# First raw-Bass version of the whole adaLN block: causal attention with stacked bf16 score operands, gated recurrence, hand-written semaphores

A Trainium2 kernel in raw Bass, reviewed for correctness before it was run.

## The reference

~~~python
import numpy as np
import jax
import jax.numpy as jnp
def _softmax(x, axis=-1):
    return jax.nn.softmax(x, axis=axis)
def _gelu(x):
    return jax.nn.gelu(x, approximate=True)
def _silu(x):
    return jax.nn.silu(x)
def _sigmoid(x):
    return jax.nn.sigmoid(x)
def _layernorm(x, axis=-1, eps=1e-05):
    m = jnp.mean(x, axis=axis, keepdims=True)
    v = jnp.var(x, axis=axis, keepdims=True)
    return (x - m) / jnp.sqrt(v + eps)
def _scatter_add(tgt, idx, src, axis=0):
    return tgt.at[idx].add(src)
def _segment_sum(src, seg, n):
    return jax.ops.segment_sum(src, seg, n)
kernel_name = 'mk_adaln_d1_jaxref_r8_4ab6e0'
def setup_inputs(seed: int=0):
    np.random.seed(seed)
    _w = jnp.asarray
    def _L0_attn_setup():
        import jax, jax.numpy as jnp
        import numpy as np
        D_MODEL = 128
        NUM_HEADS = 16
        D_K = D_MODEL // NUM_HEADS
        BATCH, SEQ = (2, 256)
        key = jax.random.key(seed)
        k = jax.random.split(key, 5)
        std = np.sqrt(2.0 / (D_MODEL + D_MODEL)).astype(np.float32)
        return {'x': jax.random.normal(k[0], (BATCH, SEQ, D_MODEL), dtype=jnp.float32), 'WQ': jax.random.normal(k[1], (D_MODEL, D_MODEL), dtype=jnp.float32) * std, 'WK': jax.random.normal(k[2], (D_MODEL, D_MODEL), dtype=jnp.float32) * std, 'WV': jax.random.normal(k[3], (D_MODEL, D_MODEL), dtype=jnp.float32) * std, 'WO': jax.random.normal(k[4], (D_MODEL, D_MODEL), dtype=jnp.float32) * std}
    _L0_attn_in = _L0_attn_setup()
    def _L0_ffn_setup():
        import jax, jax.numpy as jnp
        import numpy as np
        from jax import lax
        T, B, I, M, O = (32, 64, 128, 128, 128)
        def _xavier(key, shape):
            fan_out, fan_in = shape
            limit = float(np.sqrt(6.0 / (fan_in + fan_out)))
            return jax.random.uniform(key, shape, jnp.float32, -limit, limit)
        key = jax.random.key(seed)
        ks = jax.random.split(key, 9)
        x = jax.random.normal(ks[0], (T, B, I), jnp.float32)
        return {'x': x, 'wf': _xavier(ks[1], (M, I)), 'uf': _xavier(ks[2], (M, M)), 'bf': jnp.zeros((M,), jnp.float32), 'wi': _xavier(ks[3], (M, I)), 'ui': _xavier(ks[4], (M, M)), 'bi': jnp.zeros((M,), jnp.float32), 'wc': _xavier(ks[5], (M, I)), 'uc': _xavier(ks[6], (M, M)), 'bc': jnp.zeros((M,), jnp.float32), 'wo': _xavier(ks[7], (O, I)), 'uo': _xavier(ks[8], (O, M)), 'bo': jnp.zeros((O,), jnp.float32), 'in_c': jnp.zeros((M,), jnp.float32)}
    _L0_ffn_in = _L0_ffn_setup()
    _L0_c = _w((lambda *s: np.random.randn(*s).astype(np.float32) * 0.05)(4, 128))
    _L0_wmod = _w((lambda *s: np.random.randn(*s).astype(np.float32) * 0.05)(128, 6 * 128) * 128 ** (-0.5))
    _d = {'L0_attn_x': _L0_attn_in['x'], 'L0_attn_WQ': _L0_attn_in['WQ'], 'L0_attn_WK': _L0_attn_in['WK'], 'L0_attn_WV': _L0_attn_in['WV'], 'L0_attn_WO': _L0_attn_in['WO'], 'L0_ffn_wf': _L0_ffn_in['wf'], 'L0_ffn_uf': _L0_ffn_in['uf'], 'L0_ffn_bf': _L0_ffn_in['bf'], 'L0_ffn_wi': _L0_ffn_in['wi'], 'L0_ffn_ui': _L0_ffn_in['ui'], 'L0_ffn_bi': _L0_ffn_in['bi'], 'L0_ffn_wc': _L0_ffn_in['wc'], 'L0_ffn_uc': _L0_ffn_in['uc'], 'L0_ffn_bc': _L0_ffn_in['bc'], 'L0_ffn_wo': _L0_ffn_in['wo'], 'L0_ffn_uo': _L0_ffn_in['uo'], 'L0_ffn_bo': _L0_ffn_in['bo'], 'L0_ffn_in_c': _L0_ffn_in['in_c'], 'L0_c': _L0_c, 'L0_wmod': _L0_wmod}
    _x0 = _d['L0_attn_x']
    _d['L0_attn_x'] = jax.random.normal(jax.random.fold_in(jax.random.key(seed), 1), (4, 512, 128), dtype=_x0.dtype)
    del _x0
    return _d
def reference(L0_attn_x, L0_attn_WQ, L0_attn_WK, L0_attn_WV, L0_attn_WO, L0_ffn_wf, L0_ffn_uf, L0_ffn_bf, L0_ffn_wi, L0_ffn_ui, L0_ffn_bi, L0_ffn_wc, L0_ffn_uc, L0_ffn_bc, L0_ffn_wo, L0_ffn_uo, L0_ffn_bo, L0_ffn_in_c, L0_c, L0_wmod):
    def _L0_attn_ref(x, WQ, WK, WV, WO):
        import jax, jax.numpy as jnp
        import numpy as np
        D_MODEL = 128
        NUM_HEADS = 16
        D_K = D_MODEL // NUM_HEADS
        BATCH, SEQ = (2, 256)
        B, S, E = x.shape
        mask = jnp.where(jnp.triu(jnp.ones((S, S), dtype=bool), k=1), -jnp.inf, 0.0).astype(x.dtype)
        def heads(W):
            return (x @ W).reshape(B, S, NUM_HEADS, D_K).transpose(0, 2, 1, 3)
        Q, K, V = (heads(WQ), heads(WK), heads(WV))
        score = jnp.einsum('bhqd,bhkd->bhqk', Q, K) / jnp.sqrt(jnp.asarray(D_K, x.dtype))
        score = score + mask
        score = score - jnp.max(score, axis=-1, keepdims=True)
        score = jnp.exp(score)
        score = score / jnp.sum(score, axis=-1, keepdims=True)
        out = jnp.einsum('bhqk,bhkd->bhqd', score, V)
        out = out.transpose(0, 2, 1, 3).reshape(B, S, E)
        return out @ WO
    def _L0_ffn_ref(x, wf, uf, bf, wi, ui, bi, wc, uc, bc, wo, uo, bo, in_c):
        import jax, jax.numpy as jnp
        import numpy as np
        from jax import lax
        T, B, I, M, O = (32, 64, 128, 128, 128)
        def _xavier(key, shape):
            fan_out, fan_in = shape
            limit = float(np.sqrt(6.0 / (fan_in + fan_out)))
            return jax.random.uniform(key, shape, jnp.float32, -limit, limit)
        batch = x.shape[1]
        c0 = jnp.broadcast_to(in_c, (batch, in_c.shape[0]))
        def step(c, xt):
            ft = jax.nn.sigmoid(xt @ wf.T + c @ uf.T + bf)
            it = jax.nn.sigmoid(xt @ wi.T + c @ ui.T + bi)
            gt = jnp.tanh(xt @ wc.T + c @ uc.T + bc)
            c = ft * c + it * gt
            return (c, None)
        c_final, _ = lax.scan(step, c0, x)
        h = jnp.tanh(jnp.einsum('tbi,oi->tbo', x, wo) + c_final @ uo.T + bo)
        return h
    x = L0_attn_x
    mod = (_silu(L0_c) @ L0_wmod).reshape(L0_c.shape[0], 6, 1, -1)
    sa, ca, ga, sb, cb, gb = (mod[:, 0], mod[:, 1], mod[:, 2], mod[:, 3], mod[:, 4], mod[:, 5])
    ga = (2 * (ga >= 0) - 1) * jnp.maximum(jnp.abs(ga), 0.25)
    gb = (2 * (gb >= 0) - 1) * jnp.maximum(jnp.abs(gb), 0.25)
    h = _layernorm(x, axis=-1) * (1 + ca) + sa
    x = x + ga * _L0_attn_ref(h, L0_attn_WQ, L0_attn_WK, L0_attn_WV, L0_attn_WO)
    h = _layernorm(x, axis=-1) * (1 + cb) + sb
    x = x + gb * _L0_ffn_ref(h, L0_ffn_wf, L0_ffn_uf, L0_ffn_bf, L0_ffn_wi, L0_ffn_ui, L0_ffn_bi, L0_ffn_wc, L0_ffn_uc, L0_ffn_bc, L0_ffn_wo, L0_ffn_uo, L0_ffn_bo, L0_ffn_in_c)
    return x
_drawn_inputs = setup_inputs
def setup_inputs(seed=0):
    import zlib
    import numpy as np
    out = dict(_drawn_inputs(seed))
    spreads = {'L0_ffn_bf': (0.0, 2.0),
     'L0_ffn_bi': (0.0, 2.0),
     'L0_ffn_bc': (0.0, 0.792),
     'L0_ffn_bo': (0.0, 0.495),
     'L0_ffn_in_c': (0.0, 0.8)}
    factors = {'L0_ffn_wf': 3.248, 'L0_ffn_uf': 6.904, 'L0_ffn_ui': 4.824}
    for name, (base, spread) in spreads.items():
        noise = np.random.default_rng([zlib.crc32(name.encode()), seed]).standard_normal(out[name].shape)
        drawn = base * np.exp(spread * noise) if base else spread * noise
        out[name] = jnp.asarray(drawn.astype(out[name].dtype))
    for name, factor in factors.items():
        out[name] = (out[name] * factor).astype(out[name].dtype)
    return out
~~~

## The kernel

A first version; none has passed the check yet.

The kernel runs the full adaLN block on one core as a software pipeline over sixteen groups of four heads. Row maxima come from one score pass. They are then fed back as three extra bf16 contraction rows, so a second, transposed pass yields shifted scores ready for Exp. Q and K are each split into three bf16 parts and stacked along the contraction axis to keep close to fp32 accuracy. Layer norms, projections, the output projection and the gated recurrence fill the gaps through two shared PSUM banks taken in one static order.

~~~python
from contextlib import ExitStack
import concourse.bass as bass
from concourse import mybir
F32 = mybir.dt.float32
BF16 = mybir.dt.bfloat16
ALU = mybir.AluOpType
ACT = mybir.ActivationFunctionType
AX_X = mybir.AxisListType.X
P = 128
B, S, D = 4, 512, 128
H = 16
DK = D // H
NT = S // P
HG = 4
GB = H // HG
G = B * GB
NBANK = 10
SCALE = float(DK) ** -0.5
EPS = 1e-5
MASKED = -3.0e38
Q_PART = (0, 0, 0, 1, 1, 2)
K_PART = (0, 1, 2, 0, 1, 0)
MAX_ROW = DK * len(Q_PART)
CW = 32
EXP_LAG, PV_LAG = 2, 3
def work_order():
    work = [(-5, 0, "rows", 0), (-5, 1, "mod", 0), (0, 5, "w_in", 0), (1, 2, "w_state", 0), (2, 3, "ga", 0)]
    for b in range(B):
        s = GB * b
        work += [(s - 4, 8, "ln1_stats", b), (s - 3, 1, "ln1_apply", b), (s - 3, 3, "lnT1", b)]
        work += [(s - 3, 5, "q", b), (s - 3, 7, "k", b), (s - 3, 8, "store_q", b), (s - 3, 9, "store_k", b)]
        work += [(s - 2, 0, "stack", b), (s - 1, 5, "v", b)]
        work += [(s + 7, 4, "attnT", b), (s + 7, 6, "wo", b), (s + 7, 7, "ln2_stats", b)]
        work += [(s + 8, 0, "ln2_apply", b), (s + 8, 1, "lnT2", b)]
        work += [(s + 8, 4, "gate_f", b), (s + 8, 6, "gate_i", b), (s + 8, 8, "gate_c", b)]
    for g in range(G):
        work += [(g + 1, 0, "max_parts", g), (g + 1, 3, "maxT", g), (g + 1, 5, "max_rows", g)]
        work += [(g + PV_LAG + 1, 1, "outT", g)]
    return sorted(work, key=lambda w: w[:2])
WORK = work_order()
SHARED = ("rows", "mod", "w_in", "w_state", "ga", "lnT1", "q", "k", "v", "maxT", "outT", "attnT", "wo", "lnT2",
          "gate_f", "gate_i", "gate_c")
SHARED_AT = {w[2:]: n for n, w in enumerate(w for w in WORK if w[2] in SHARED)}
NORMS = [(w[2][:3], w[3]) for w in WORK if w[2] in ("ln1_stats", "ln2_stats")]
STEPS = [(s, k) for s in range(WORK[0][0], WORK[-1][0] + 1) for k in range(NBANK)]
def work_at(s, k):
    return [w[2:] for w in WORK if w[:2] == (s, k)]
def exp_bank(k):
    pair, j = divmod(k, NBANK // 2)
    a, b = 2 * pair, 2 * pair + 1
    return ([(a, 0, 0, 512)], [(b, 0, 0, 512)], [(a, 1, 0, 384), (a, 3, 384, 128)],
            [(b, 1, 0, 384), (b, 3, 384, 128)], [(a, 2, 0, 256), (b, 2, 256, 256)])[j]
def max_bank(k):
    pair, j = divmod(k, NBANK // 2)
    a, b = 2 * pair, 2 * pair + 1
    return ([(a, 3, 0, 512)], [(b, 3, 0, 512)], [(a, 2, 0, 384), (a, 0, 384, 128)],
            [(b, 2, 0, 384), (b, 0, 384, 128)], [(a, 1, 0, 256), (b, 1, 256, 256)])[j]
def strip(h, j):
    return next((k, c0) for k in range(NBANK) for hh, jj, c0, _ in exp_bank(k) if (hh, jj) == (h, j))
def adaln_block(nc, x, WQ, WK, WV, WO, wf, uf, bf, wi, ui, bi, wc, uc, bc, wo, uo, bo, in_c, c, wmod, out):
    ctx = ExitStack()
    with ctx:
        def sb(name, shape, dt=F32):
            return ctx.enter_context(nc.sbuf_tensor(name, shape, dt))
        def sem(name):
            return ctx.enter_context(nc.semaphore(name))
        parts_dram = nc.dram_tensor("parts", [B, 2, 3, P, S], BF16, kind="Internal")
        x_sb = sb("x_sb", [P, B, NT, D])
        x2_sb = sb("x2_sb", [P, B, NT, D])
        w_qkv = sb("w_qkv", [P, 3, D])
        wo_sb = sb("wo_sb", [P, D])
        wo_gated = sb("wo_gated", [P, B, D])
        ffn_w = sb("ffn_w", [P, 8, D])
        ffn_wT = sb("ffn_wT", [P, 8, D])
        wmod_sb = sb("wmod_sb", [P, 6 * D])
        rows = sb("rows", [B + 5, D])
        cols = sb("cols", [P, B + 5])
        half_bias = sb("half_bias", [P, 2])
        silu_sb = sb("silu_sb", [P, 3, B])
        silu_wide = sb("silu_wide", [P, B, P])
        mod = sb("mod", [P, 6, B])
        gb_sb = sb("gb_sb", [P, 3, B])
        ga_sb = sb("ga_sb", [P, 3, B * D])
        ident = sb("ident", [P, P])
        ident_b = sb("ident_b", [P, P], BF16)
        mask2 = sb("mask2", [P, 2, P], BF16)
        m_half = sb("m_half", [P, NT])
        stats = sb("stats", [P, 2, NT, 6])
        meanvar = sb("meanvar", [P, 2, NT, 2])
        rstd = sb("rstd", [P, 2, 2, NT])
        z_sb = sb("z_sb", [P, 2, NT, D])
        hT = sb("hT", [P, S])
        h2T = sb("h2T", [P, B, S])
        rem = sb("rem", [P, 2, S])
        parts = sb("parts_sb", [P, 2, 3, S], BF16)
        Qst = sb("Qst", [P, 2, H, S], BF16)
        Kst = sb("Kst", [P, 2, H, S], BF16)
        Vst = sb("Vst", [P, 2, NT, H, CW])
        negm = sb("negm", [P, 2, HG, NT])
        mrest = sb("mrest", [P, HG * NT])
        mparts = sb("mparts", [P, 2, 3, HG * NT], BF16)
        mrow = sb("mrow", [3 * HG * NT, 2, P], BF16)
        Pr = sb("Pr", [P, 2, NBANK, 512])
        oT = sb("oT", [P, 2, S])
        recip = sb("recip", [P, NT * HG])
        attn = sb("attn", [P, NT, D])
        attnT = sb("attnT", [P, S])
        gates = sb("gates", [P, 3, S])
        fc = sb("fc", [P, S])
        ig = sb("ig", [P, S])
        state2 = sb("state2", [P, S])
        h_out, hg = Pr[:, 0, 0:B], Pr[:, 0, B:2 * B]
        y_sb = Pr[:, 1, 0:B].rearrange("p b (i d) -> p b i d", i=NT)
        def bank(name):
            return ctx.enter_context(nc.psum_tensor(name, [P, 512], F32))
        ps_max = [bank(f"ps_max{n}") for n in range(3)]
        ps_exp = [bank(f"ps_exp{n}") for n in range(2)]
        ps_out = bank("ps_out")
        ps_shared = [bank(f"ps_shared{n}") for n in range(2)]
        ps_h = [ps_max[0], ps_max[1], ps_max[2], ps_out]
        ps_y = [ps_exp[0], ps_exp[1], ps_shared[0], ps_shared[1]]
        x_in = [sem(f"x_in{b}") for b in range(B)]
        rows_in, wmod_in, w_in, ffnw_in, wo_in = (sem(n) for n in ("rows_in", "wmod_in", "w_in", "ffnw_in", "wo_in"))
        ident_made, consts_made, stacks_clear, v_ones = (sem(n) for n in ("ident_made", "consts_made", "stacks_clear", "v_ones"))
        shared_filled = sem("shared_filled")
        shared_drained = [sem("shared_drained0"), sem("shared_drained1")]
        max_filled, max_drained = sem("max_filled"), sem("max_drained")
        exp_filled, exp_drained = sem("exp_filled"), sem("exp_drained")
        masked = sem("masked")
        out_filled, out_drained = sem("out_filled"), sem("out_drained")
        max_split, mrow_stored = sem("max_split"), [sem("mrow_in0"), sem("mrow_in1")]
        parts_hi, parts_mid, parts_lo = sem("parts_hi"), sem("parts_mid"), sem("parts_lo")
        parts_out = [sem("parts_out_q"), sem("parts_out_k")]
        stack_in = [sem("stack_in0"), sem("stack_in1")]
        ln_stats, ln_rstd, ln_z = sem("ln_stats"), sem("ln_rstd"), sem("ln_z")
        silu_tanh, silu_ready, mod_ready = sem("silu_tanh"), sem("silu_ready"), sem("mod_ready")
        wo_ready, wide_ready = sem("wo_ready"), sem("wide_ready")
        state_ready = sem("state_ready")
        h_filled, h_ready, hg_ready, y_filled, y_ready, y_out = (sem(n) for n in ("h_filled", "h_ready", "hg_ready", "y_filled", "y_ready", "y_out"))
        dve_step, pool_step, act_step = sem("dve_step"), sem("pool_step"), sem("act_step")
        def wait_filled(eng, kind, n):
            eng.wait_ge(shared_filled, SHARED_AT[kind, n] + 1)
        def shared_bank(kind, n):
            return ps_shared[SHARED_AT[kind, n] % 2]
        def drained_by(kind, n):
            return shared_drained[SHARED_AT[kind, n] % 2]
        def wait_drained(eng, kind, n):
            eng.wait_ge(drained_by(kind, n), SHARED_AT[kind, n] // 2 + 1)
        def stacks_loaded(b):
            return 16 * (12 * (b // 2 + 1) + b // 2)
        block = ctx.enter_context(nc.Block())
        @block.sync
        def _(sp):
            sp.dma_start(x_sb[:, 0], x[0].rearrange("(i p) d -> p i d", p=P)).then_inc(x_in[0], 16)
            sp.dma_start(wmod_sb[:], wmod[:, :]).then_inc(wmod_in, 16)
            for n, w in enumerate((WQ, WK, WV)):
                sp.dma_start(w_qkv[:, n], w[:, :]).then_inc(w_in, 16)
            for b in range(1, B):
                sp.dma_start(x_sb[:, b], x[b].rearrange("(i p) d -> p i d", p=P)).then_inc(x_in[b], 16)
            for s, k in STEPS:
                for kind, n in work_at(s, k):
                    if kind in ("store_q", "store_k"):
                        op = "qk".index(kind[-1])
                        sp.wait_ge(parts_lo, 2 * n + op + 1)
                        sp.dma_start(parts_dram[n, op].rearrange("t p s -> p t s"), parts[:, op]).then_inc(parts_out[op], 16)
                    elif kind == "stack":
                        if n < 2:
                            sp.wait_ge(stacks_clear, n + 1)
                        else:
                            sp.wait_ge(exp_filled, NBANK * GB * (n - 1))
                            sp.dma_start(Qst[MAX_ROW:MAX_ROW + 3, n % 2], Qst[96:99, n % 2]).then_inc(stack_in[n % 2], 16)
                        for op, (stack, part) in enumerate(((Qst, Q_PART), (Kst, K_PART))):
                            sp.wait_ge(parts_out[op], 16 * (n + 1))
                            for t, p in enumerate(part):
                                sp.dma_start(stack[DK * t:DK * (t + 1), n % 2],
                                             parts_dram[n, op, p].rearrange("(h d) s -> d h s", d=DK)).then_inc(stack_in[n % 2], 16)
                        if n == 0:
                            for i, w in enumerate((wf, wi, wc, wo, uf, ui, uc, uo)):
                                sp.dma_start(ffn_w[:, i], w[:, :]).then_inc(ffnw_in, 16)
                            sp.dma_start(wo_sb[:], WO[:, :]).then_inc(wo_in, 16)
                    elif kind == "max_rows":
                        wait_drained(sp, "maxT", n)
                        if n >= 2:
                            sp.wait_ge(mrow_stored[n % 2], 16 * (n // 2))
                        b, h = n // GB, HG * (n % GB)
                        sp.dma_start(Qst[MAX_ROW:MAX_ROW + 3, b % 2, h:h + HG, :], mrow[:, n % 2]).then_inc(mrow_stored[n % 2], 16)
            for b in range(B):
                sp.wait_ge(y_ready, b + 1)
                sp.dma_start(out[b].rearrange("(i p) d -> p i d", p=P), y_sb[:, b]).then_inc(y_out, 16)
            sp.wait_ge(y_out, 16 * B)
        @block.gpsimd
        def _(pool):
            steps = [0]
            def link(ins):
                steps[0] += 1
                ins.then_inc(pool_step, 1)
                pool.wait_ge(pool_step, steps[0])
            link(nc.gpsimd.memset(ident[:], 0.0))
            nc.gpsimd.affine_select(out=ident[:], in_=ident[:], compare_op=ALU.not_equal, fill=1.0, base=0,
                                    pattern=[[-1, P]], channel_multiplier=1).then_inc(ident_made, 1)
            nc.gpsimd.memset(m_half[:], -0.5)
            link(nc.gpsimd.memset(mask2[:], 0.0))
            pool.wait_ge(ident_made, 1)
            nc.gpsimd.tensor_copy(ident_b[:], ident[:])
            nc.gpsimd.affine_select(out=mask2[:], in_=mask2[:], compare_op=ALU.is_ge, fill=MASKED, base=0,
                                    pattern=[[0, 2], [-1, P]], channel_multiplier=1).then_inc(consts_made, 1)
            nc.gpsimd.memset(Qst[:, 0].rearrange("p h s -> p (h s)").bitcast(F32), 0.0)
            nc.gpsimd.memset(Kst[:, 0], 1.0).then_inc(stacks_clear, 1)
            for s, k in STEPS:
                for kind, n in work_at(s, k):
                    if kind in ("ln1_stats", "ln2_stats"):
                        m = NORMS.index((kind[:3], n))
                        pool.wait_ge(ln_stats, m + 1)
                        link(nc.gpsimd.tensor_scalar(rstd[:, m % 2, 0], meanvar[:, m % 2, :, 1], EPS, None, ALU.add))
                        nc.gpsimd.tensor_tensor(out=rstd[:, m % 2, 1], in0=rstd[:, m % 2, 0], in1=m_half[:],
                                                op=ALU.pow).then_inc(ln_rstd, 1)
                    elif kind in ("q", "k"):
                        op = "qk".index(kind)
                        pool.wait_ge(parts_mid, 2 * n + op + 1)
                        nc.gpsimd.tensor_tensor(out=parts[:, op, 2], in0=rem[:, op], in1=parts[:, op, 1],
                                                op=ALU.subtract).then_inc(parts_lo, 1)
                        if (kind, n) == ("k", 0):
                            nc.gpsimd.memset(Vst[:], 0.0)
                            link(nc.gpsimd.memset(Qst[:, 1].rearrange("p h s -> p (h s)").bitcast(F32), 0.0))
                            nc.gpsimd.memset(Vst[:, :, :, :, DK:DK + 1], 1.0).then_inc(v_ones, 1)
                            nc.gpsimd.memset(Kst[:, 1], 1.0).then_inc(stacks_clear, 1)
                    elif kind == "max_parts":
                        pool.wait_ge(max_drained, NBANK * (n + 1))
                        if n >= 2:
                            wait_filled(pool, "maxT", n - 2)
                        m, mp = negm[:, n % 2].rearrange("p h i -> p (h i)"), mparts[:, n % 2]
                        link(nc.gpsimd.tensor_copy(mp[:, 0], m))
                        link(nc.gpsimd.tensor_tensor(out=mrest[:], in0=m, in1=mp[:, 0], op=ALU.subtract))
                        link(nc.gpsimd.tensor_copy(mp[:, 1], mrest[:]))
                        nc.gpsimd.tensor_tensor(out=mp[:, 2], in0=mrest[:], in1=mp[:, 1], op=ALU.subtract).then_inc(max_split, 1)
                g = s - EXP_LAG
                if k % 5 == 4 and 0 <= g < G:
                    pool.wait_ge(exp_drained, NBANK * g + k + 1)
                    first = Pr[:, g % 2, k - 4:k]
                    for blocks in (first[:, :, 0:P], first[:, 2:4, 384:512],
                                   Pr[:, g % 2, k].rearrange("p (h q) -> p h q", h=2)[:, :, 0:P]):
                        last = nc.gpsimd.affine_select(out=blocks, in_=blocks, compare_op=ALU.is_ge, fill=0.0, base=0,
                                                       pattern=[[0, blocks.shape[1]], [1, P]], channel_multiplier=-1)
                    last.then_inc(masked, 1)
        @block.scalar
        def _(act):
            for n, v in enumerate((bf, bi, bc, bo, in_c)):
                act.dma_start(rows[B + n:B + n + 1, :], v.rearrange("(a n) -> a n", a=1)).then_inc(rows_in, 16)
            act.dma_start(rows[0:B, :], c[:, :]).then_inc(rows_in, 16)
            for s, k in STEPS:
                for kind, n in work_at(s, k):
                    if kind not in SHARED or kind in ("mod", "ga", "outT", "wo"):
                        continue
                    src, done = shared_bank(kind, n), drained_by(kind, n)
                    wait_filled(act, kind, n)
                    if kind == "rows":
                        nc.scalar.activation(cols[:], src[:, 0:B + 5], ACT.Copy).then_inc(done, 1)
                        wait_drained(act, kind, n)
                        nc.scalar.activation(silu_sb[:, 0], cols[:, 0:B], ACT.Tanh, scale=0.5).then_inc(silu_tanh, 1)
                        nc.scalar.activation(half_bias[:], cols[:, B:B + 2], ACT.Copy, scale=0.5).then_inc(act_step, 1)
                    elif kind == "w_in":
                        nc.scalar.activation(ffn_wT[:, 0:4].rearrange("p n m -> p (n m)"), src[:], ACT.Copy).then_inc(done, 1)
                    elif kind == "w_state":
                        nc.scalar.activation(ffn_wT[:, 4:8].rearrange("p n m -> p (n m)"), src[:], ACT.Copy, scale=0.5).then_inc(done, 1)
                    elif kind == "lnT1":
                        act.wait_ge(mod_ready, 1)
                        if n:
                            wait_filled(act, "v", n - 1)
                        nc.scalar.activation(hT[:], src[:], ACT.Identity, scale=mod[:, 1, n:n + 1],
                                             bias=mod[:, 0, n:n + 1]).then_inc(done, 1)
                    elif kind in ("q", "k"):
                        op = "qk".index(kind)
                        if n:
                            act.wait_ge(parts_out[op], 16 * n)
                        nc.scalar.activation(parts[:, op, 0], src[:], ACT.Copy).then_inc(parts_hi, 1)
                    elif kind == "v":
                        act.wait_ge(v_ones, 1)
                        if n >= 2:
                            act.wait_ge(out_filled, GB * (n - 1))
                        nc.scalar.activation(Vst[:, n % 2, :, :, 0:DK], src[:].rearrange("p (i h d) -> p i h d", i=NT, d=DK),
                                             ACT.Copy).then_inc(done, 1)
                    elif kind == "maxT":
                        if n >= 2:
                            act.wait_ge(mrow_stored[n % 2], 16 * (n // 2))
                        nc.scalar.activation(mrow[:, n % 2], src[0:3 * HG * NT, 0:P // 2].bitcast(BF16), ACT.Copy).then_inc(done, 1)
                    elif kind == "attnT":
                        if n:
                            wait_filled(act, "wo", n - 1)
                        nc.scalar.activation(attnT[:], src[:], ACT.Copy).then_inc(done, 1)
                    elif kind == "lnT2":
                        nc.scalar.activation(h2T[:, n], src[:], ACT.Identity, scale=mod[:, 4, n:n + 1],
                                             bias=mod[:, 3, n:n + 1]).then_inc(done, 1)
                    else:
                        i = "fic".index(kind[-1])
                        if (kind, n) == ("gate_f", 0):
                            act.wait_ge(act_step, 1)
                        act.wait_ge(state_ready, n + 1)
                        nc.scalar.activation(gates[:, i], src[:], ACT.Tanh, scale=1.0 if kind == "gate_c" else 0.5,
                                             bias=cols[:, B + 2:B + 3] if kind == "gate_c" else half_bias[:, i:i + 1]).then_inc(done, 1)
                g = s - EXP_LAG
                if 0 <= g < G:
                    if k == 0 and g >= 2:
                        act.wait_ge(out_filled, g - 1)
                    act.wait_ge(exp_filled, NBANK * g + k + 1)
                    nc.scalar.activation(Pr[:, g % 2, k], ps_exp[(NBANK * g + k) % 2][:], ACT.Exp, scale=SCALE).then_inc(exp_drained, 1)
                g = s - PV_LAG
                if k == 8 and 0 <= g < G:
                    act.wait_ge(out_filled, g + 1)
                    if g >= 2:
                        wait_filled(act, "outT", g - 2)
                    nc.scalar.activation(oT[:, g % 2], ps_out[:], ACT.Copy).then_inc(out_drained, 1)
            for t in range(B):
                act.wait_ge(h_filled, t + 1)
                nc.scalar.activation(h_out[:, t], ps_h[t][:], ACT.Tanh, bias=cols[:, B + 3:B + 4]).then_inc(h_ready, 1)
        @block.vector
        def _(dve):
            steps = [0]
            def link(ins):
                steps[0] += 1
                ins.then_inc(dve_step, 1)
                dve.wait_ge(dve_step, steps[0])
            def signed_floor(out_, gate, sign, magnitude):
                link(nc.vector.tensor_scalar(sign, gate, 0.0, 2.0, ALU.is_ge, ALU.mult))
                link(nc.vector.scalar_tensor_tensor(out=magnitude, in0=gate, scalar=-1.0, in1=gate, op0=ALU.mult, op1=ALU.max))
                link(nc.vector.tensor_scalar(magnitude, magnitude, 0.25, None, ALU.max))
                link(nc.vector.scalar_tensor_tensor(out=out_, in0=sign, scalar=1.0, in1=magnitude, op0=ALU.subtract, op1=ALU.mult))
            for s, k in STEPS:
                for kind, n in work_at(s, k):
                    if kind in ("mod", "ga", "wo", "outT"):
                        wait_filled(dve, kind, n)
                        src, done = shared_bank(kind, n), drained_by(kind, n)
                    if kind == "rows":
                        dve.wait_ge(silu_tanh, 1)
                        link(nc.vector.scalar_tensor_tensor(out=silu_sb[:, 1], in0=silu_sb[:, 0], scalar=1.0, in1=cols[:, 0:B],
                                                            op0=ALU.add, op1=ALU.mult))
                        nc.vector.tensor_scalar(silu_sb[:, 2], silu_sb[:, 1], 0.5, None, ALU.mult).then_inc(silu_ready, 1)
                    elif kind == "mod":
                        nc.vector.tensor_copy(mod[:].rearrange("p m b -> p (m b)"), src[:, 0:6 * B]).then_inc(done, 1)
                        wait_drained(dve, kind, n)
                        for m in (1, 4):
                            last = nc.vector.tensor_scalar(mod[:, m], mod[:, m], 1.0, None, ALU.add)
                        last.then_inc(mod_ready, 1)
                        signed_floor(gb_sb[:, 2], mod[:, 5], gb_sb[:, 0], gb_sb[:, 1])
                        dve.wait_ge(silu_ready, 1)
                        for b in range(B):
                            last = nc.vector.tensor_copy(silu_wide[:, b], silu_sb[:, 2, b:b + 1].broadcast_to([P, P]))
                        last.then_inc(wide_ready, 1)
                        link(nc.vector.memset(state2[:], 0.0))
                        nc.vector.tensor_scalar(state2[:], state2[:], cols[:, B + 4:B + 5], 2.0, ALU.add, ALU.mult).then_inc(state_ready, 1)
                    elif kind == "ga":
                        nc.vector.tensor_copy(ga_sb[:, 0], src[:]).then_inc(done, 1)
                        wait_drained(dve, kind, n)
                        signed_floor(ga_sb[:, 0], ga_sb[:, 0], ga_sb[:, 1], ga_sb[:, 2])
                        dve.wait_ge(wo_in, 16)
                        for b in range(B):
                            last = nc.vector.tensor_tensor(out=wo_gated[:, b], in0=wo_sb[:], in1=ga_sb[:, 0, b * D:(b + 1) * D], op=ALU.mult)
                        last.then_inc(wo_ready, 1)
                    elif kind in ("ln1_stats", "ln2_stats"):
                        m = NORMS.index((kind[:3], n))
                        if kind == "ln1_stats":
                            dve.wait_ge(x_in[n], 16)
                            src = x_sb[:, n]
                        else:
                            wait_drained(dve, "wo", n)
                            src = x2_sb[:, n]
                        if m >= 2:
                            dve.wait_ge(ln_rstd, m - 1)
                        for i in range(NT):
                            last = nc.vector.bn_stats(stats[:, m % 2, i], src[:, i])
                        link(last)
                        for i in range(NT):
                            last = nc.vector.bn_aggr(meanvar[:, m % 2, i], stats[:, m % 2, i])
                        last.then_inc(ln_stats, 1)
                    elif kind in ("ln1_apply", "ln2_apply"):
                        m = NORMS.index((kind[:3], n))
                        src = x_sb[:, n] if kind == "ln1_apply" else x2_sb[:, n]
                        dve.wait_ge(ln_rstd, m + 1)
                        if m >= 2:
                            wait_filled(dve, "lnT" + NORMS[m - 2][0][-1], NORMS[m - 2][1])
                        for i in range(NT):
                            last = nc.vector.tensor_scalar(z_sb[:, m % 2, i], src[:, i], meanvar[:, m % 2, i, 0:1],
                                                           rstd[:, m % 2, 1, i:i + 1], ALU.subtract, ALU.mult)
                        last.then_inc(ln_z, 1)
                    elif kind in ("q", "k"):
                        op = "qk".index(kind)
                        dve.wait_ge(parts_hi, 2 * n + op + 1)
                        nc.vector.tensor_tensor(out=rem[:, op], in0=shared_bank(kind, n)[:], in1=parts[:, op, 0],
                                                op=ALU.subtract).then_inc(drained_by(kind, n), 1)
                        wait_drained(dve, kind, n)
                        nc.vector.tensor_copy(parts[:, op, 1], rem[:, op]).then_inc(parts_mid, 1)
                    elif kind == "outT":
                        t = src[:].rearrange("p (i c v) -> p i c v", i=NT, v=CW)
                        if n and n % GB == 0:
                            wait_filled(dve, "attnT", n // GB - 1)
                        r = recip[:].rearrange("p (i c) -> p i c", i=NT)
                        link(nc.vector.reciprocal(r, t[:, :, :, DK]))
                        h = HG * DK * (n % GB)
                        nc.vector.tensor_tensor(out=attn[:, :, h:h + HG * DK].rearrange("p i (c v) -> p i c v", v=DK),
                                                in0=t[:, :, :, 0:DK], in1=r.unsqueeze(3).broadcast_to([P, NT, HG, DK]),
                                                op=ALU.mult).then_inc(done, 1)
                    elif kind == "wo":
                        nc.vector.tensor_tensor(out=x2_sb[:, n].rearrange("p i d -> p (i d)"), in0=src[:],
                                                in1=x_sb[:, n].rearrange("p i d -> p (i d)"), op=ALU.add).then_inc(done, 1)
                    elif kind == "gate_c":
                        for name in ("gate_f", "gate_i", "gate_c"):
                            wait_drained(dve, name, n)
                        nc.vector.scalar_tensor_tensor(out=fc[:], in0=gates[:, 0], scalar=1.0, in1=state2[:], op0=ALU.add, op1=ALU.mult)
                        link(nc.vector.scalar_tensor_tensor(out=ig[:], in0=gates[:, 1], scalar=1.0, in1=gates[:, 2], op0=ALU.add, op1=ALU.mult))
                        nc.vector.scalar_tensor_tensor(out=state2[:], in0=fc[:], scalar=0.5, in1=ig[:], op0=ALU.mult, op1=ALU.add).then_inc(state_ready, 1)
                if 0 <= s < G:
                    g = s
                    if k == 0 and g >= 2:
                        dve.wait_ge(max_split, g - 1)
                    dve.wait_ge(max_filled, NBANK * g + k + 1)
                    pb = ps_max[(NBANK * g + k) % 3]
                    m = negm[:, g % 2]
                    tiles = max_bank(k)
                    if tiles[0][3] == tiles[-1][3]:
                        h0, i = tiles[0][:2]
                        nc.vector.tensor_reduce(out=m[:, h0:h0 + len(tiles), i], in_=pb[:].rearrange("p (h k) -> p h k", h=len(tiles)),
                                                axis=AX_X, op=ALU.max, negate=True).then_inc(max_drained, 1)
                    else:
                        for h, i, c0, w in tiles:
                            last = nc.vector.tensor_reduce(out=m[:, h, i:i + 1], in_=pb[:, c0:c0 + w], axis=AX_X, op=ALU.max, negate=True)
                        last.then_inc(max_drained, 1)
            for t in range(B):
                dve.wait_ge(h_ready, t + 1)
                nc.vector.tensor_scalar(hg[:, t], h_out[:, t], gb_sb[:, 2, t:t + 1], None, ALU.mult).then_inc(hg_ready, 1)
                dve.wait_ge(y_filled, t + 1)
                nc.vector.tensor_tensor(out=y_sb[:, t].rearrange("p i d -> p (i d)"), in0=ps_y[t][:],
                                        in1=x2_sb[:, t].rearrange("p i d -> p (i d)"), op=ALU.add).then_inc(y_ready, 1)
        @block.tensor
        def _(pe):
            def fills(ins):
                ins.then_inc(shared_filled, 1)
            for s, k in STEPS:
                if 0 <= s < G:
                    g = s
                    b, h0 = g // GB, HG * (g % GB)
                    if k == 0:
                        pe.wait_ge(stack_in[b % 2], stacks_loaded(b))
                        pe.wait_ge(consts_made, 1)
                    n = NBANK * g + k
                    if n >= 3:
                        pe.wait_ge(max_drained, n - 2)
                    pb = ps_max[n % 3]
                    for t, (h, i, c0, w) in enumerate(max_bank(k)):
                        nc.tensor.matmul(pb[:, c0:c0 + w], Qst[:, b % 2, h0 + h, P * i:P * (i + 1)], Kst[:, b % 2, h0 + h, 0:w],
                                         start=t == 0, stop=False, skip_group_check=True)
                    if k % 5 < 2:
                        diag, rhs = pb[:, 384:512], mask2[:, 0]
                    elif k % 5 < 4:
                        diag, rhs = pb[:, 256:512], mask2[:].rearrange("p a k -> p (a k)")
                    else:
                        diag, rhs = pb[:].rearrange("p (a k) -> p a k", a=2)[:, :, P:2 * P], mask2[:]
                    nc.tensor.matmul(diag, ident_b[:], rhs, start=False, stop=True, skip_group_check=True).then_inc(max_filled, 1)
                for kind, n in work_at(s, k):
                    if kind not in SHARED:
                        continue
                    at = SHARED_AT[kind, n]
                    if at >= 2:
                        pe.wait_ge(shared_drained[at % 2], at // 2)
                    pb = shared_bank(kind, n)
                    if kind == "rows":
                        pe.wait_ge(ident_made, 1)
                        pe.wait_ge(rows_in, 16 * 6)
                        fills(nc.tensor.transpose(pb[:, 0:B + 5], rows[:, :], ident[0:B + 5, 0:B + 5]))
                    elif kind in ("w_in", "w_state"):
                        pe.wait_ge(ffnw_in, 16 * 8)
                        for i in range(4):
                            last = nc.tensor.transpose(pb[:, P * i:P * (i + 1)], ffn_w[:, 4 * (kind == "w_state") + i], ident[:])
                        fills(last)
                    elif kind == "mod":
                        pe.wait_ge(silu_ready, 1)
                        pe.wait_ge(wmod_in, 16)
                        for m in range(6):
                            last = nc.tensor.matmul(pb[:, m * B:(m + 1) * B], wmod_sb[:, m * D:(m + 1) * D], silu_sb[:, 2], start=True, stop=True)
                        fills(last)
                    elif kind == "ga":
                        pe.wait_ge(wide_ready, 1)
                        for b in range(B):
                            last = nc.tensor.matmul(pb[:, b * D:(b + 1) * D], silu_wide[:, b], wmod_sb[:, 2 * D:3 * D], start=True, stop=True)
                        fills(last)
                    elif kind in ("lnT1", "lnT2"):
                        m = NORMS.index(("ln" + kind[-1], n))
                        pe.wait_ge(ln_z, m + 1)
                        for i in range(NT):
                            last = nc.tensor.transpose(pb[:, P * i:P * (i + 1)], z_sb[:, m % 2, i], ident[:])
                        fills(last)
                    elif kind in ("q", "k"):
                        wait_drained(pe, "lnT1", n)
                        pe.wait_ge(w_in, 16 * 3)
                        fills(nc.tensor.matmul(pb[:], w_qkv[:, "qk".index(kind)], hT[:], start=True, stop=True))
                    elif kind == "v":
                        for i in range(NT):
                            last = nc.tensor.matmul(pb[:, P * i:P * (i + 1)], hT[:, P * i:P * (i + 1)], w_qkv[:, 2], start=True, stop=True)
                        fills(last)
                    elif kind == "maxT":
                        pe.wait_ge(max_split, n + 1)
                        fills(nc.tensor.transpose(pb[0:3 * HG * NT, 0:P // 2].bitcast(BF16),
                                                  mparts[:, n % 2].rearrange("p t m -> p (t m)"), ident_b[:]))
                    elif kind == "outT":
                        pe.wait_ge(out_drained, n + 1)
                        for i in range(NT):
                            last = nc.tensor.transpose(pb[:, P * i:P * (i + 1)], oT[:, n % 2, P * i:P * (i + 1)], ident[:])
                        fills(last)
                    elif kind == "attnT":
                        wait_drained(pe, "outT", GB * n + GB - 1)
                        for i in range(NT):
                            last = nc.tensor.transpose(pb[:, P * i:P * (i + 1)], attn[:, i], ident[:])
                        fills(last)
                    elif kind == "wo":
                        wait_drained(pe, "attnT", n)
                        pe.wait_ge(wo_ready, 1)
                        for i in range(NT):
                            last = nc.tensor.matmul(pb[:, P * i:P * (i + 1)], attnT[:, P * i:P * (i + 1)], wo_gated[:, n], start=True, stop=True)
                        fills(last)
                    else:
                        i = "fic".index(kind[-1])
                        wait_drained(pe, "lnT2", n)
                        pe.wait_ge(state_ready, n + 1)
                        if (kind, n) == ("gate_f", 0):
                            wait_drained(pe, "w_in", 0)
                            wait_drained(pe, "w_state", 0)
                        nc.tensor.matmul(pb[:], ffn_wT[:, i], h2T[:, n], start=True, stop=False)
                        fills(nc.tensor.matmul(pb[:], ffn_wT[:, 4 + i], state2[:], start=False, stop=True))
                g = s - EXP_LAG
                if 0 <= g < G:
                    b, h0 = g // GB, HG * (g % GB)
                    if k == 0:
                        pe.wait_ge(mrow_stored[g % 2], 16 * (g // 2 + 1))
                    n = NBANK * g + k
                    if n >= 2:
                        pe.wait_ge(exp_drained, n - 1)
                    for h, j, c0, w in exp_bank(k):
                        last = nc.tensor.matmul(ps_exp[n % 2][:, c0:c0 + w], Kst[:, b % 2, h0 + h, P * j:P * (j + 1)],
                                                Qst[:, b % 2, h0 + h, P * j:S], start=True, stop=True)
                    last.then_inc(exp_filled, 1)
                g = s - PV_LAG
                if k in (1, 3, 5, 7) and 0 <= g < G:
                    j = k // 2
                    b, h0 = g // GB, HG * (g % GB)
                    if j == 0:
                        pe.wait_ge(masked, 2 * (g + 1))
                        wait_drained(pe, "v", b)
                        if g:
                            pe.wait_ge(out_drained, g)
                    for h in range(HG):
                        bk, c0 = strip(h, j)
                        last = nc.tensor.matmul(ps_out[CW * h:CW * (h + 1), P * j:S], Vst[:, b % 2, j, h0 + h],
                                                Pr[:, g % 2, bk, c0:c0 + S - P * j], start=j == 0, stop=j == NT - 1)
                    if j == NT - 1:
                        last.then_inc(out_filled, 1)
            pe.wait_ge(max_drained, NBANK * G)
            pe.wait_ge(out_drained, G)
            for t in range(B):
                nc.tensor.matmul(ps_h[t][:], ffn_wT[:, 3], h2T[:, t], start=True, stop=False)
            pe.wait_ge(state_ready, B + 1)
            for t in range(B):
                nc.tensor.matmul(ps_h[t][:], ffn_wT[:, 7], state2[:], start=False, stop=True).then_inc(h_filled, 1)
            pe.wait_ge(exp_drained, NBANK * G)
            for t in range(B):
                pe.wait_ge(hg_ready, t + 1)
                if t == 2:
                    wait_drained(pe, "gate_i", B - 1)
                    wait_drained(pe, "gate_c", B - 1)
                for i in range(NT):
                    last = nc.tensor.transpose(ps_y[t][:, P * i:P * (i + 1)], hg[:, t, P * i:P * (i + 1)], ident[:])
                last.then_inc(y_filled, 1)
_INS = ["L0_attn_x", "L0_attn_WQ", "L0_attn_WK", "L0_attn_WV", "L0_attn_WO", "L0_ffn_wf", "L0_ffn_uf", "L0_ffn_bf",
        "L0_ffn_wi", "L0_ffn_ui", "L0_ffn_bi", "L0_ffn_wc", "L0_ffn_uc", "L0_ffn_bc", "L0_ffn_wo", "L0_ffn_uo",
        "L0_ffn_bo", "L0_ffn_in_c", "L0_c", "L0_wmod"]
def kernel(**inputs):
    import numpy as np
    import concourse.bacc as bacc
    from concourse.bass_utils import run_bass_kernel_spmd
    nc = bacc.Bacc("TRN2", target_bir_lowering=False, num_devices=1)
    arrays, args = {}, []
    for name in _INS:
        a = np.ascontiguousarray(inputs[name])
        arrays[f"in_{name}"] = a
        args.append(nc.dram_tensor(f"in_{name}", a.shape, mybir.dt.from_np(a.dtype), kind="ExternalInput").ap())
    out = nc.dram_tensor("out", (B, S, D), F32, kind="ExternalOutput").ap()
    adaln_block(nc, *args, out)
    r = run_bass_kernel_spmd(nc, [arrays], core_ids=[0])
    return r.results[0]["out"]
~~~

## The check

The check is the build for the chip, then a run in the instruction-level simulator with its race detector on. The run must end, and the outputs must be finite and agree with the reference within bounds. The ways it can end:

A. it passes
B. a data race: two accesses to the same memory (SBUF, PSUM or DRAM) that nothing orders, a PSUM bank conflict among them
C. a semaphore race: a wait that different increments can meet, or an increment or clear that is not ordered with a wait and can change what the wait sees
D. deadlock or hang: instructions wait on each other for ever, whether the build finds the cycle, the simulator stops, or the run times out
E. NaN or inf turns up in an output or on the way
F. wrong values: finite, but they differ from the reference by more than the check allows
G. a read of memory that was never written or still holds another tile's data, or an access out of bounds
H. the build refuses the kernel: no space, an operand or instruction that the hardware rules do not allow, or a check of the builder such as low-precision accumulation
I. the chip stops the program with an error

## The review, before the run

**Shared PSUM banks.** `SHARED_AT` orders 77 uses, from rows = 0 to gate_c 3 = 76. The fill at index `at` waits `shared_drained[at % 2] >= at // 2`, and every kind has exactly one drain. For q and k that is DVE's `rem` subtract, after ACT's `parts_hi`. ACT and DVE both increment these semaphores, but the next fill of the same bank separates the increments. The tail reuse is covered: gate_i 3 is index 75 (bank 1) and gate_c 3 is 76 (bank 0). PE waits for both before `ps_y[2]`.

**Max and exp banks.** Bank n waits `max_drained >= n - 2` over three buffers, or `exp_drained >= n - 1` over two. Both counts are exact. The diagonal columns match `max_bank`: 384:512, then 256:512, then the second half of each 256. The three `affine_select` regions match `exp_bank`.

**Qst/Kst reuse.** Each batch loads 12 DMAs, plus one zeroing DMA from batch 2 on. `stacks_loaded` gives 192 and then 400, which agrees. Reloading waits `exp_filled >= 40*(n-1)`, the last reader of the old batch. `max_rows` is ordered after the max pass through max_drained, max_split, maxT fill and maxT drain. Exp waits on `mrow_stored`.

**Parts and DRAM staging.** ACT waits `parts_out[op] >= 16*n` before overwriting, and the hi, mid and lo counts are 2n+op+1. Loads wait for the store's full 16. `rem` is protected through the same chain.

**Pr, oT, Vst, negm, z_sb.** Each double buffer waits on the reader two uses back. Aliasing `h_out`, `hg` and `y_sb` into `Pr` is safe because PE waits `out_drained >= G` before any `h_filled`.

**Same-engine dependences.** Read-after-write pairs go through `link`, a wait on the producer's own semaphore, or a chain through another engine that waited for it. The one bare reuse is `recip` at outT 13 to 15 (indices 68, 69, 70), where no semaphore chain separates the old read from the new write. It is a write after read on one in-order engine, which should be accepted.

**Deadlock.** Taking (s, k) steps in order, every wait points to an earlier step, or to an engine that comes earlier within the same step. SP's wait at (4n-2, 0) needs PE at (4n-3, 9), whose max rows SP has already sent. No cycle was found.

**Recurrence.** `state2` holds 2c and the u weights are halved, so `0.5*(1+tf)*state2 + (1+ti)*tg` is right. The scan runs over axis 0 with 512 columns, as in the reference. `state_ready` counts to 5.

**Numerics.** Six bf16 products and a three-part max keep near-fp32 scores. The mask of -3e38 stays finite in bf16. Denominators include the maximum term, so they are not zero. The remaining matmuls are fp32.

**Uninitialised reads.** Qst, Kst and Vst are fully cleared or set. Every exp bank fills 512 columns, and j = 0 writes all of `ps_out`.

**Space.** The listed tensors total 211,196 bytes per partition. The Trainium skill's SBUF page gives about 208 KiB usable, or 212,992 bytes. That fits with under 2 KiB to spare. PSUM uses exactly eight banks.

**Least trusted place.** The PV accumulation into `ps_out[CW * h:CW * (h + 1), P * j:S]` starts on 512 columns and stops on the last 128. Four quadrants of one bank are open at once, without the `skip_group_check=True` that the max pass uses. By the Trainium skill's PSUM page, written bits are cleared per bank and quadrant, so the arithmetic holds. A builder or simulator group check stricter than that could object.

Second is the `max_rows` DMA, from `[48, 128]` into `[3, 4, 512]`. The element order agrees (t, h, i, p), but it relies on differing shapes being accepted. GpSimd `ALU.pow` and the five-dimensional Vst memsets are smaller builder risks.

Chances: A 0.54, B 0.08, C 0.03, D 0.04, E 0.01, F 0.07, G 0.04, H 0.18, I 0.01.

Forecast: A

## The result

The version failed with a data race.

~~~text
RaceCondition: Single-core race (core 0)
WRITE(recip) without proper synchronization with prior op READ(recip) which is DVE instruction #388, but this WRITE is only synchronized with DVE instructions through #387.
Prior Instruction I-1773 : DVE TensorTensor wait:S[dve_step]>=34 out=[dt.float32@attn_set+32:[[512, 128], [128, 4], [1, 32]]] in=[dt.float32@ps_shared0_set:[[512, 128], [32, 16], [1, 8]], dt.float32@recip_set:[[16, 128], [1, 16], [0, 8]]] op=AluOpType.mult  update:S[shared_drained0]++1
Current Instruction I-1775 : DVE Reciprocal wait:S[shared_filled]>=70 out=[dt.float32@recip_set:[[16, 128], [1, 16]]] in=[dt.float32@ps_shared1_set+8:[[512, 128], [32, 16]]]  update:S[dve_step]++1
~~~

## The repair

A later version passed the same check. Against the failing version:

~~~diff
--- before.py
+++ after.py
@@ -228,6 +228,8 @@
                         pool.wait_ge(max_drained, NBANK * (n + 1))
                         if n >= 2:
                             wait_filled(pool, "maxT", n - 2)
+                        if n:
+                            pool.wait_ge(max_split, n)
                         m, mp = negm[:, n % 2].rearrange("p h i -> p (h i)"), mparts[:, n % 2]
                         link(nc.gpsimd.tensor_copy(mp[:, 0], m))
                         link(nc.gpsimd.tensor_tensor(out=mrest[:], in0=m, in1=mp[:, 0], op=ALU.subtract))
@@ -392,6 +394,8 @@
                         t = src[:].rearrange("p (i c v) -> p i c v", i=NT, v=CW)
                         if n and n % GB == 0:
                             wait_filled(dve, "attnT", n // GB - 1)
+                        if n:
+                            wait_drained(dve, "outT", n - 1)
                         r = recip[:].rearrange("p (i c) -> p i c", i=NT)
                         link(nc.vector.reciprocal(r, t[:, :, :, DK]))
                         h = HG * DK * (n % GB)
@@ -402,6 +406,7 @@
                         nc.vector.tensor_tensor(out=x2_sb[:, n].rearrange("p i d -> p (i d)"), in0=src[:],
                                                 in1=x_sb[:, n].rearrange("p i d -> p (i d)"), op=ALU.add).then_inc(done, 1)
                     elif kind == "gate_c":
+                        dve.wait_ge(state_ready, n + 1)
                         for name in ("gate_f", "gate_i", "gate_c"):
                             wait_drained(dve, name, n)
                         nc.vector.scalar_tensor_tensor(out=fc[:], in0=gates[:, 0], scalar=1.0, in1=state2[:], op0=ALU.add, op1=ALU.mult)
~~~

## Which parts matter

Each of these was run through the same check:

- only the part of the repair at lines 231 to 231 (from `m, mp = negm[:, n % 2].rearrange("p h i -> p (h i)"), mparts[:, n % 2]`) of the failing version: failed with a data race, as before
- only the part of the repair at lines 395 to 395 (from `r = recip[:].rearrange("p (i c) -> p i c", i=NT)`) of the failing version: passed the check
- only the part of the repair at lines 405 to 405 (from `for name in ("gate_f", "gate_i", "gate_c"):`) of the failing version: failed with a data race, as before

## Why

The fault is in the `outT` branch of the vector program, which reuses the single buffer `recip` on every trip. Each trip writes it with `link(nc.vector.reciprocal(r, t[:, :, :, DK]))`. It then reads it in the multiply whose operand is `in1=r.unsqueeze(3).broadcast_to([P, NT, HG, DK])`.

The `link` orders write before read within one trip. The multiply itself only does `.then_inc(done, 1)`, and between `outT` 13 and `outT` 14 no DVE line waits on that increment before `recip` is overwritten. This is a write after a read on one engine.

On most trips the order arrives indirectly, through the two shared PSUM banks. A PE fill with index `at` first runs `pe.wait_ge(shared_drained[at % 2], at // 2)`, so it waits for the drain of use `at - 2`. If the next `outT` lies at least two indices later, DVE's wait on `shared_filled` implies that the previous multiply has finished.

Sorting `WORK` gives these indices for `outT` 0 to 15: 16, 18, 23, 25, 31, 36, 41, 43, 49, 54, 56, 58, 63, 68, 69, 70. Every gap is at least two until the end of the pipeline. There `maxT` stops (its last use is index 64), so `outT` 13, 14 and 15 become neighbours.

The message fits this count:
- The Reciprocal waits `S[shared_filled]>=70` and reads `ps_shared1`, which is index 69, `outT` 14.
- The TensorTensor reads `ps_shared0`, updates `shared_drained0` and writes `attn` at offset 32. That is index 68, `outT` 13, since 32 * (13 % 4) = 32.
- Its `dve_step` wait of 34 equals the number of links up to the reciprocal of `outT` 13.

The fill of index 69 waits for `shared_drained[1]` to reach 34, which is the drain of index 67, not 68. DVE does nothing between the two trips: the max pass ended at step 15 and the next DVE work after `outT` 14 is at step 19. Its last wait on its own work is the link after the reciprocal of `outT` 13, which fits "synchronized with DVE instructions through #387". The multiply, #388, is not covered.

The repair that counts is `if n:` with `wait_drained(dve, "outT", n - 1)` before the reciprocal. For `outT` 14 it waits for `shared_drained0` to reach 68 // 2 + 1 = 35, the increment made by the multiply of `outT` 13. The read has then finished before the write, so this is a real order and not only a silenced check. The run of this part alone passed.

The other two additions have nothing to do with the failure: each one alone failed as before. By reading, both are already implied.
- `pool.wait_ge(max_split, n)`: PE waits for the same count at `maxT` n-1, and only then issues the later max banks of group n. DVE drains those, and GpSimd already waits for all of them through `max_drained`.
- `dve.wait_ge(state_ready, n + 1)`: ACT waits for the same count before each gate Tanh, and DVE waits for those drains.

The message names one pair. The same gap of one between `outT` 14 and `outT` 15 is a second unordered pair by the arithmetic, but no message shown reports it.

## On a chip

Not settled: the Trainium skill's VectorE page reports stale data for same-engine read-after-write without a semaphore, but gives no measurement of a write after a read. Its account of the DVE says the next op does not start until the pipe empties, but also that an op that is not held starts earlier; by its model this Reciprocal, whose operands all start at partition 0 like the multiply's, is not held. No chip run is shown, so harm is neither shown nor ruled out.

## The review in hindsight

The review found the exact place and then let it go. It wrote that `recip` at `outT` 13 to 15 (indices 68, 69, 70) is "The one bare reuse" and that "no semaphore chain separates the old read from the new write". It closed this with "It is a write after read on one in-order engine, which should be accepted", gave B 0.08 and chose A.

The assumption was that program order on DVE counts as order for the race detector. No line of the kernel supports that. The review's own rule covered only "Read-after-write pairs", so the write-after-read case had been left without a rule.

The code held the contrary hint. On all earlier trips the reuse of `recip` was ordered, because the indices lie at least two apart and the fill of `at` waits for the drain of `at - 2`. The last trips simply lose that order. With a detector in the check, an admitted unordered pair should have made B the leading letter. The index count itself was right and matches the message.

## What to carry to other kernels

A scratch buffer reused on every trip by one engine needs a wait that covers its last reader, or an explicit drain of that engine after that reader, before the next write; this race detector does not take program order on DVE for either. Where the order comes only indirectly, through a rotating bank or another engine's work, count the distances at the end of the pipeline too, since the spacing can shrink when other work drops out. A suspicion that ends in "should be accepted" is still open until a line of code closes it.
